# A change to a kernel

A Trainium2 kernel in Tile. Each change is traced through the code before it is run; then its result is given, and at the end why.

## The inputs

From the reference program:

~~~python
kernel_name = 'mk_gnn_preln_d1_gnn_r8_c1a144'
def setup_inputs(seed: int=0):
    np.random.seed(seed)
    _w = jnp.asarray
    def _rec_inputs():
        import jax
        import jax.numpy as jnp
        _gk = jax.random.key(seed)
        x = -0.0005121 + 1.001 * jax.random.normal(jax.random.fold_in(_gk, 1), (12500, 64), jnp.float32)
        _s = jax.random.randint(jax.random.fold_in(_gk, 2), (200000,), 0, 12500, jnp.int32)
        _d = jax.random.randint(jax.random.fold_in(_gk, 3), (200000,), 0, 12500, jnp.int32)
        _loop = jnp.arange(12500, dtype=jnp.int32)
        src = jnp.concatenate([_s, _d, _loop])
        dst = jnp.concatenate([_d, _s, _loop])
        _o = jnp.argsort(dst, stable=True)
        src = src[_o]
        dst = dst[_o]
        edge_attr_32 = -9.77346e-05 + 0.999888 * jax.random.normal(jax.random.fold_in(_gk, 12), (412500, 32), jnp.float32)
        return (x, src, dst, edge_attr_32)
    x, src, dst, edge_attr_32 = _rec_inputs()
    def _L0_gnn_setup():
        import jax, jax.numpy as jnp
        import numpy as np
        N_NODES = 6250
        N_EDGES = 200000
        NODE_DIM = 64
        EDGE_DIM = 32
        UNITS = 64
        def _glorot(key, shape):
            fan_in, fan_out = (shape[0], shape[1])
            lim = jnp.sqrt(6.0 / (fan_in + fan_out))
            return jax.random.uniform(key, shape, jnp.float32, -lim, lim)
        key = jax.random.key(seed)
        ks = jax.random.split(key, 16)
        msg_in = 2 * NODE_DIM + EDGE_DIM
        upd_in = NODE_DIM + UNITS
        return {'node_features': jax.random.normal(ks[0], (N_NODES, NODE_DIM), jnp.float32), 'edge_features': jax.random.normal(ks[1], (N_EDGES, EDGE_DIM), jnp.float32), 'senders': jax.random.randint(ks[2], (N_EDGES,), 0, N_NODES, jnp.int32), 'receivers': jnp.sort(jax.random.randint(ks[3], (N_EDGES,), 0, N_NODES, jnp.int32)), 'W1': _glorot(ks[4], (msg_in, UNITS)), 'b1': jnp.zeros((UNITS,), jnp.float32), 'W2': _glorot(ks[5], (UNITS, UNITS)), 'b2': jnp.zeros((UNITS,), jnp.float32), 'Wa1': _glorot(ks[6], (msg_in, UNITS)), 'ba1': jnp.zeros((UNITS,), jnp.float32), 'Wa2': _glorot(ks[7], (UNITS, 1)), 'ba2': jnp.zeros((1,), jnp.float32), 'Wu1': _glorot(ks[8], (upd_in, UNITS)), 'bu1': jnp.zeros((UNITS,), jnp.float32), 'Wu2': _glorot(ks[9], (UNITS, UNITS)), 'bu2': jnp.zeros((UNITS,), jnp.float32)}
    _L0_gnn_all = _L0_gnn_setup()
    _L0_gnn_in = {k: v for k, v in _L0_gnn_all.items() if k in ('W1', 'b1', 'W2', 'b2', 'Wa1', 'ba1', 'Wa2', 'ba2', 'Wu1', 'bu1', 'Wu2', 'bu2')}
    del _L0_gnn_all
    return {'x': x, 'src': src, 'dst': dst, 'edge_attr_32': edge_attr_32, 'L0_gnn_W1': _L0_gnn_in['W1'], 'L0_gnn_b1': _L0_gnn_in['b1'], 'L0_gnn_W2': _L0_gnn_in['W2'], 'L0_gnn_b2': _L0_gnn_in['b2'], 'L0_gnn_Wa1': _L0_gnn_in['Wa1'], 'L0_gnn_ba1': _L0_gnn_in['ba1'], 'L0_gnn_Wa2': _L0_gnn_in['Wa2'], 'L0_gnn_ba2': _L0_gnn_in['ba2'], 'L0_gnn_Wu1': _L0_gnn_in['Wu1'], 'L0_gnn_bu1': _L0_gnn_in['bu1'], 'L0_gnn_Wu2': _L0_gnn_in['Wu2'], 'L0_gnn_bu2': _L0_gnn_in['bu2']}
~~~

## The kernel

This version passes the check below. Parts that the changes do not touch are left out, as marked.

~~~python
from contextlib import ExitStack
import concourse.bass as bass
import concourse.tile as tile
from concourse import bass_isa, mybir
from concourse._compat import with_exitstack
from concourse.masks import make_identity
F32 = mybir.dt.float32
I32 = mybir.dt.int32
AF = mybir.ActivationFunctionType
ALU = mybir.AluOpType
AX = mybir.AxisListType
ENG = mybir.EngineType
PSUM = bass.MemoryType.PSUM
DRAM = bass.MemoryType.DRAM
P = 128
EP = 128
D = 64
DE = 32
U = 64
C = 2 * U
S1 = U + 1
K = 8
G = 16
R = 32
SHIFT = 8
W = R + SHIFT
WR = 64
H = K // 2
E2 = H * EP
B = 4
ACTS = 6
WINS = 3
NQ = 4
NC = 8
TABLES = 4
RAW = 4
STEP = 24
WARM = 3
ROUND = 12582912.0
WIDE = 128
EPS = 1e-5
NEG = -3.0e38
BIG = 3.0e38
PARTS = [("pair", 4 * C), ("we", C), ("bias", C), ("wu2h", 2 * D), ("wa2", U), ("bu2", D), ("w2b", U), ("wu1a", U), ("wu2", D), ("ba2", 1), ("w_bup", 2 * U), ("bu1", 1)]
HALVED = 3
WHY = "a receiver's number; windows past the last node are padded"
@with_exitstack
def gnn_kernel(ctx: ExitStack, tc: tile.TileContext, n_edges, x, src, dst, dst_row, first, edge,
               weights, out):
    nc = tc.nc
    NB = x.shape[0] // P
    T = src.shape[1]
    NG = T // K
    NP = NB * P
    CB = 14 if NB % 14 == 0 else 2
    full = n_edges // EP
    const = ctx.enter_context(tc.tile_pool(name="const", bufs=1))
    dram = ctx.enter_context(tc.tile_pool(name="dram", bufs=1, space=DRAM))
    ts_d = dram.tile([NP, C], F32, name="ts_d")
    tr_d = dram.tile([NP + WR, C], F32, name="tr_d")
    bu_d = dram.tile([U, NB, P], F32, name="bu_d")
    NT = -(-NB // NC)
    bq_d = dram.tile([NT, P, P // 2 * NC], F32, name="bq_d")
    xb_d = dram.tile([NT, P, NC * D], F32, name="xb_d")
    ident = const.tile([P, P], F32, name="ident")
    make_identity(nc, ident)
    w_all = const.tile([P, sum(n for _, n in PARTS)], F32, name="w_all")
# ... lines 68 to 78 left out
    src_full = const.tile([P, T], I32, name="src_sb")
    src_sb = src_full[:EP]
    base_sb = const.tile([1, NG + 1], I32, name="base_sb")
    iota_w = const.tile([P, 2, W], F32, name="iota_w")
    nc.gpsimd.iota(iota_w, pattern=[[-SHIFT, 2], [1, W]], base=0, channel_multiplier=0,
                   allow_small_or_imprecise_dtypes=True)
    iota_p = const.tile([P, 1], F32, name="iota_p")
# ... lines 86 to 88 left out
    real = const.tile([EP, K], F32, name="real")
# ... lines 90 to 92 left out
    unreal = const.tile([EP, K], F32, name="unreal")
    nc.vector.tensor_scalar(unreal, real, 1.0, BIG, op0=ALU.subtract, op1=ALU.mult)
    zero = const.tile([P, P], F32, name="zero")
    nc.vector.memset(zero, 0.0)
    ones = const.tile([P, P], F32, name="ones")
    nc.vector.memset(ones, 1.0)
    starts = list(range(0, NG - 11, B)) + [NG - 11, NG - 9] + list(range(NG - 7, NG))
    NS = len(starts)
    nmax = const.tile([P, NS + 1], F32, name="nmax")
    nc.vector.memset(nmax[:, 0:1], BIG)
    total = const.tile([P, 1], F32, name="total")
    nc.vector.memset(total, 0.0)
    start = const.tile([P, 2], F32, name="start")
    nc.vector.memset(start[:, 0:1], 0.0)
    nc.vector.memset(start[:, 1:2], BIG)
    bases = const.tile([33, NG + 1], I32, name="bases")
    nc.vector.memset(bases[0:1, NG:], 0)
    nc.vector.memset(bases[32:33, NG:], 0)
    acts = [const.tile([EP, K, S1], F32, name=f"acts{i}") for i in range(ACTS)]
    for a in acts:
        nc.vector.memset(a[:, :, U:S1], 1.0)
    wins = [const.tile([P, 2, 2, C], F32, name=f"wins{i}") for i in range(WINS)]
    for w in wins:
        nc.vector.memset(w, 0.0)
    stack = const.tile([2 * D, C], F32, name="stack")
    w2t = const.tile([U, S1], F32, name="w2t")
    w2u = const.tile([S1, 2, U], F32, name="w2u")
    dloc = const.tile([EP, T], F32, name="dloc")
    bj = const.tile([P, NG, 2], F32, name="bj")
    hT = const.tile([2 * D, NB // 2, P], F32, name="hT")
    far = const.tile([EP, 3], F32, name="far")
    wrong = const.tile([EP, 1], I32, name="wrong")
    gather = ctx.enter_context(tc.tile_pool(name="gather", bufs=6))
    with tc.tile_pool(name="node1", bufs=1) as node1, \
            tc.tile_pool(name="node", bufs=2) as node, \
            tc.tile_pool(name="node_ps", bufs=2, space=PSUM) as node_ps:
        x_v = x.rearrange("(p b) d -> p b d", b=NB)
        nc.sync.dma_start(src_full[:, :RAW * K], src[:, :RAW * K])
        raws = [gather.tile([P, K, C], F32, name="gs").rearrange("p k c -> p (k c)").rearrange(
# ... lines 132 to 140 left out
        for c, n in chunks:
            xc = node.tile([P, CB, D], F32, name="xc", bufs=min(len(chunks), 8))[:, :n, :]
# ... lines 143 to 149 left out
        dst_full = node1.tile([P, T], I32, name="dst_sb")
        nc.sync.dma_start(dst_full, dst)
        dst_sb = dst_full[:EP]
        base_full = node1.tile([P, NG], I32, name="base_p")
# ... lines 154 to 156 left out
        pin = tc.keep_in_program_order
        def windows():
# ... lines 159 to 171 left out
            fall = node1.tile([EP, NG - 1], F32, name="fall")
            pin(nc.vector.tensor_tensor(fall, base_p[:, :NG - 1], base_p[:, 1:], ALU.subtract))
            pin(nc.vector.tensor_reduce(far[:, 2:3], fall, AX.X, ALU.max))
        eps = node1.tile([P, 1], F32, name="eps")
        nc.vector.memset(eps, EPS)
        pin(nc.scalar.activation(node1.tile([P, 1], F32, name="spare"), eps, AF.Sqrt))
        xms, sqs, rstds, hs, tss = ({} for _ in range(5))
        def squares(i):
            subtract(i)
            square(i)
        def subtract(i):
            n = chunks[i][1]
            total = node.tile([P, CB], F32, name="total")[:, :n]
            pin(nc.vector.tensor_reduce(total, xcs[i], AX.X, ALU.add))
            xm = xms[i] = xcs[i]
            pin(nc.vector.scalar_tensor_tensor(xm, total[:, :, None].to_broadcast([P, n, D]), -1.0 / D,
                                               xcs[i], op0=ALU.mult, op1=ALU.add))
        def square(i):
            n = chunks[i][1]
            sq = sqs[i] = node.tile([P, CB, D], F32, name="sq", bufs=3)[:, :n, :]
            pin(nc.scalar.activation(sq, xms[i], AF.Square))
        def totals(i):
            n = chunks[i][1]
            rstd = rstds[i] = node.tile([P, CB], F32, name="rstd")[:, :n]
            pin(nc.vector.tensor_reduce(rstd, sqs.pop(i), AX.X, ALU.add))
        def deviation(i):
            pin(nc.scalar.activation(rstds[i], rstds[i], AF.Sqrt, bias=eps, scale=1.0 / D))
        def normal(i):
            n = chunks[i][1]
            rstd = rstds.pop(i)
            pin(nc.vector.reciprocal(rstd, rstd))
            h = hs[i] = node.tile([P, CB, D], F32, name="h")[:, :n, :]
            pin(nc.vector.scalar_tensor_tensor(h, xms.pop(i), 0.0,
                                               rstd[:, :, None].to_broadcast([P, n, D]),
                                               op0=ALU.max, op1=ALU.mult))
        def transpose(i):
            c, nn = chunks[i]
            h = hs.pop(i)
            pts = []
            for b in range(0, nn, 8):
                n = min(8, nn - b)
                pt = node_ps.tile([P, 4, P], F32, name="pt")
                for k in range(n // 2):
                    pin(nc.tensor.transpose(pt[:, k, :], h[:, b + 2 * k:b + 2 * k + 2, :], ident))
                q = (c + b) // 2
                pin(nc.scalar.copy(hT[:, q:q + n // 2, :], pt[:, :n // 2, :]))
        def rows_of(pn, r, c, m):
            for k in range(m // 2):
                for h in range(2):
                    rows = slice(h * D, (h + 1) * D)
                    pin(nc.tensor.matmul(pn[:, h, k, :], hT[rows, c // 2 + k, :],
                                         w_pair[rows, r, h * C:(h + 1) * C], start=True, stop=True))
        def senders(i, first, last):
            c, nn = chunks[i]
            last = min(last, nn)
            if first == 0:
                tss[i] = node.tile([P, CB, C], F32, name="ts")[:, :nn, :]
            ts = tss[i]
            for b in range(first, last, 8):
                m = min(8, last - b)
                pn = node_ps.tile([P, 2, 4, C], F32, name="pn", bufs=3)
# ... lines 233 to 237 left out
        def products():
            w2t_ps = node_ps.tile([P, 4, P], F32, name="pt")[:U, 0, :S1]
            pin(nc.tensor.transpose(w2t_ps, w2b, ident[:S1, :S1]))
            pin(nc.scalar.copy(w2t, w2t_ps))
            w2u_ps = node_ps.tile([P, 4, P], F32, name="pt")[:S1, 0, :U]
            pin(nc.tensor.matmul(w2u_ps, w2t, wu1a, start=True, stop=True))
            pin(nc.scalar.copy(w2u, w2u_ps[:, None, :].to_broadcast([S1, 2, U])))
            for w in wins:
                for r in range(2):
                    rows = slice(WR + r * DE, WR + (r + 1) * DE)
                    pin(nc.scalar.copy(w[rows, :, r, :], we[rows, None, :].to_broadcast([DE, 2, C])))
        RD = 2 * K
        raw_sum, raw_dev = ([node1.tile([P, RD], F32, name=f"{k}{a}") for a in range(RAW // 2)]
# ... lines 251 to 253 left out
        def raw_center(a):
            pin(nc.vector.tensor_reduce(raw_sum[a], flats[a], AX.X, ALU.add))
            pin(nc.vector.scalar_tensor_tensor(flats[a], raw_sum[a][:, :, None].to_broadcast([P, RD, D]), -1.0 / D,
                                               flats[a], op0=ALU.mult, op1=ALU.add))
            sq = raw_sq[a] = node_ps.tile([P, 2, 4, C], F32, name="pn", bufs=3).rearrange(
                "p h k c -> p (h k c)").rearrange("p (r d) -> p r d", d=D)
            pin(nc.scalar.activation(sq, flats[a], AF.Square))
        def raw_total(a):
            pin(nc.vector.tensor_reduce(raw_dev[a], raw_sq.pop(a), AX.X, ALU.add))
            pin(nc.scalar.activation(raw_dev[a], raw_dev[a], AF.Sqrt, bias=eps, scale=1.0 / D))
        def raw_normal(a):
            pin(nc.vector.reciprocal(raw_dev[a], raw_dev[a]))
            pin(nc.vector.scalar_tensor_tensor(flats[a], flats[a], 0.0, raw_dev[a][:, :, None].to_broadcast([P, RD, D]),
                                               op0=ALU.max, op1=ALU.mult))
        def raw_turn(a):
            for r in range(2):
                pt = node_ps.tile([P, 4, P], F32, name="pt")
                for k in range(4):
                    pin(nc.tensor.transpose(pt[:, k, :], raws[a][:, r, 2 * k:2 * k + 2, :], ident))
                pin(nc.scalar.copy(raws[a][:, r, :, :], pt))
# ... lines 274 to 304 left out
        for c, nn in chunks:
            if c in raw_work:
                raw_work[c]()
            tr = node.tile([P, CB, C], F32, name="tr")[:, :nn, :]
            for b in range(0, nn, 8):
                n = min(8, nn - b)
                pn = node_ps.tile([P, 2, 4, C], F32, name="pn", bufs=3)
# ... lines 312 to 323 left out
def tile_bias(tc, c, first, v, work, ps, bus):
    nc = tc.nc
    pin = tc.keep_in_program_order
    m = min(NC, v["NB"] - c)
    if first:
        bus[c] = work.tile([U, P * NC], F32, name="bu", bufs=1)[:, :P * m]
    elif m <= 4:
        return
    i = 0 if first else 4
    n = min(4, m - i)
    pb = ps.tile([P, 4, P], F32, name="mt")[:, :n // 2, :]
    pin(nc.tensor.matmul(pb, v["w_bup"], v["hT"][:, (c + i) // 2:(c + i + n) // 2, :], start=True, stop=True))
    to = bus[c].rearrange("u (h p b) -> u h p b", h=2, b=m)
    for b in range(i, i + n):
        r = b % 2
        if b >= i + 2 and m // 2 > 1:
            continue
        q = 2 if m // 2 > 1 else 1
        rows = slice(r * U, (r + 1) * U)
        pin(nc.vector.tensor_scalar(
            to[:, :, :, b:b + 2 * q - 1:2],
            pb[rows, (b - i) // 2:(b - i) // 2 + q, :].rearrange("u q (h p) -> u h p q", h=2),
            v["bu1"][rows], None, op0=ALU.add))
def tile_bias_out(tc, c, v, bus):
    m = min(NC, v["NB"] - c)
    for h in range(2):
        tc.nc.sync.dma_start(v["bq_d"][c // NC, h * U:(h + 1) * U, :P // 2 * m],
                             bus[c][:, h * P // 2 * m:(h + 1) * P // 2 * m])
def halves(ap, c, n, h, NB):
    return ap.rearrange("(h p b) d -> h p b d", h=2, b=NB)[h, :, c:c + n, :].rearrange("p (k i) d -> p k (i d)", k=2)
def tile_rest(tc, c, step, v, work, rest):
    nc = tc.nc
    n = min(NC, v["NB"] - c)
    if step == 0:
        xt = rest[c] = work.tile([P, 4 * P], F32, name="xt", bufs=1)[:, :n * D]
        for h in range(2):
            nc.sync.dma_start(xt[:, h * n // 2 * D:(h + 1) * n // 2 * D], halves(v["x"], c, n, h, v["NB"]))
    elif step == 1:
        xv = rest[c].rearrange("p (b d) -> p b d", d=D)
        tc.keep_in_program_order(
            nc.vector.tensor_tensor(xv, xv, v["bu2_r"][:, None, :].to_broadcast([P, n, D]), ALU.add))
    else:
        nc.sync.dma_start(v["xb_d"][c // NC, :, :n * D], rest.pop(c))
def one_pass(tc, n_edges, v):
    nc = tc.nc
    NB, T, NG, NP, NT = (v[k] for k in ("NB", "T", "NG", "NP", "NT"))
# ... lines 370 to 376 left out
    AHEAD = 2
    starts, NS, nmax, total, start, ones, bases, acts, wins, stack, w2u = (
        v[k] for k in ("starts", "NS", "nmax", "total", "start", "ones", "bases", "acts", "wins",
                       "stack", "w2u"))
    batch = [sum(1 for i in starts if i <= g) - 1 for g in range(NG)]
    size = [e - i for i, e in zip(starts, starts[1:] + [NG])]
    pin = tc.keep_in_program_order
    with ExitStack() as ctx:
        keep = ctx.enter_context(tc.tile_pool(name="keep", bufs=1))
        NH = NP // 2
        sums = keep.tile([P, NH + 2 * W], F32, name="sums")
        stand = keep.tile([P, NH + 2 * W], F32, name="stand")
        base_lo, base_hi = bases[0:1], bases[32:33]
        scale = keep.tile([P, NS], F32, name="scale")
        inv = keep.tile([P, 1], F32, name="inv")
        eos = [keep.tile([P, NQ * H * P], F32, name=f"eo{i}") for i in range(2)]
        dbs = keep.tile([P, NQ * H * P], F32, name="dbs")
        hT = v["hT"].rearrange("d b p -> d (b p)")
        with tc.tile_pool(name="work2", bufs=2) as work2, \
                tc.tile_pool(name="small", bufs=3) as small, \
                tc.tile_pool(name="pre_ps", bufs=AHEAD + 1, space=PSUM) as pre_ps, \
                tc.tile_pool(name="one_ps", bufs=1, space=PSUM) as one_ps:
            pes, gss, lgs, ps_, psums, sps, pps, ees, mts, sms = ({} for _ in range(10))
            at_sp, at_lo, at_hi, bus, rest = {}, {}, {}, {}, {}
            tr_w = bass.AP(tensor=tr_d.tensor, offset=tr_d.offset,
                           ap=[[C, NP + WR - SHIFT], [SHIFT * C, 2], [1, C]])
            def registers(g, engine, at, base=base_sb, top=NP - 1):
                n = min(NQ, NG + (base is not base_sb) - g)
                _, regs = nc.values_load_multi_w_load_instructions(
                    base[0:1, g:g + n], engines=[engine], min_val=0, max_val=top,
                    skip_runtime_bounds_check_because=WHY)
                for i in range(n):
                    at[g + i] = regs[i]
            def load(g):
                t = g * K
                if g % NQ == 0:
                    registers(g, ENG.SP, at_sp)
                full = None if g < RAW else gather.tile([P, K, C], F32, name="gs")
                gss[g] = full
                for j in range(0 if g < RAW else K):
                    rows = WIDE if j == 3 else EP
                    nc.gpsimd.indirect_dma_start(
                        out=full[:rows, j, :], out_offset=None, in_=ts_d[:, :],
                        in_offset=bass.IndirectOffsetOnAxis(ap=src_full[:rows, t + j:t + j + 1], axis=0))
                if g % NQ == 0:
                    n = min(NQ, NG - g) * E2
                    eo = eos[g // NQ % 2]
                    i = g // NQ % 2
                    db = dbs[i * WR:(i + 1) * WR].bitcast(I32)
                    for i in range(g, min(g + NQ, NG)):
                        e = slice((i - g) * E2, (i - g + 1) * E2)
                        ees[i] = eo[:, e], db[:, e]
                    nc.sync.dma_start(eo[WR:, :n],
                                      edge[:, g * E2:g * E2 + n])
                    for r in range(2):
                        nc.sync.dma_start(
                            db[r * R:(r + 1) * R, :n],
                            bass.AP(tensor=dst_row.tensor, offset=dst_row[r:r + 1, g * E2:].offset,
                                    ap=[[0, R], [1, n]]))
                eo, db = ees.pop(g)
                win = wins[g % WINS]
                for r in range(2):
                    nc.sync.dma_start(win[r * R:(r + 1) * R, :, r, :],
                                      tr_w[bass.ds(at_sp[g], R), :, :])
                for h in range(2):
                    e = slice(h * E2 // 2, (h + 1) * E2 // 2)
                    pin(nc.vector.tensor_scalar(eo[:WR, e], db[:, e], bj[g // NQ % 2 * WR:(g // NQ % 2 + 1) * WR, g, h:h + 1], None,
                                                op0=ALU.is_equal))
                pe = pes[g] = pre_ps.tile([P, K, C], F32, name="pe")[:EP]
                for q in range(H):
                    pin(nc.tensor.matmul(pe[:, 2 * q:2 * q + 2, :], eo[:, q * EP:(q + 1) * EP],
                                         win[:, q // 2, :, :], start=True,
                                         stop=g >= RAW))
                    if g < RAW:
                        turned = v["raws"][g // 2][:, g % 2].rearrange("p k d -> p (k d)")
                        pin(nc.tensor.matmul(pe[:, 2 * q:2 * q + 2, :], turned[:, q * EP:(q + 1) * EP],
                                             v["w_pair"][:, 0], start=False, stop=True))
            def begin(g):
                gs = gss.pop(g)
                sm = sms[g] = work2.tile([EP, K, C], F32, name="sm", bufs=2)
                if g < RAW:
                    pin(nc.vector.tensor_copy(sm, pes[g]))
                else:
                    pin(nc.vector.tensor_tensor(sm, pes[g], gs, ALU.add))
                pin(nc.scalar.activation(pes[g], sm, AF.Tanh))
            def end(g, then=None):
                s = batch[g]
                if g == starts[s]:
                    lgs[s] = small.tile([EP, B * K], F32, name="lg")
                gs, th = sms.pop(g), pes.pop(g)
                def message():
                    pin(nc.vector.scalar_tensor_tensor(acts[g % ACTS][:, :, 0:U], th[:, :, U:C], 1.0,
                                                       gs[:, :, U:C], op0=ALU.add, op1=ALU.mult))
                if g < NG - 1:
                    message()
                att = th[:, :, 0:U]
                pin(nc.vector.scalar_tensor_tensor(att, th[:, :, 0:U], 1.0, gs[:, :, 0:U],
                                                   op0=ALU.add, op1=ALU.mult))
                pin(nc.vector.tensor_tensor(att, att, wa2[:EP, None, :].to_broadcast([EP, K, U]),
                                            ALU.mult))
                k = (g - starts[s]) * K
                pin(nc.vector.tensor_reduce(lgs[s][:, k:k + K], att, AX.X, ALU.add))
                if then:
                    then()
                if g == starts[s] + size[s] - 1:
                    mts[s] = top(s)
                if g == NG - 1:
                    message()
            def top(s):
                n = size[s] * K
                lg = lgs[s]
                pin(nc.vector.tensor_tensor(lg[:, :n], lg[:, :n], ba2_c[:EP].to_broadcast([EP, n]), ALU.add))
                if s == NS - 1:
                    pin(nc.vector.tensor_tensor(lg[:, n - K:n], lg[:, n - K:n], real, ALU.mult))
                    pin(nc.vector.tensor_tensor(lg[:, n - K:n], lg[:, n - K:n], unreal, ALU.add))
                mx = small.tile([EP, 1], F32, name="mx")
                pin(nc.vector.tensor_reduce(mx, lg[:, :n], AX.X, ALU.max))
                mt = one_ps.tile([P, 4, P], F32, name="mt")[:, 0, :EP]
                pin(nc.tensor.transpose(mt, mx.to_broadcast([EP, P]), ident[:EP, :EP]))
                return mt
            def weigh(s):
                n = size[s] * K
                gm = small.tile([P, 1], F32, name="gm")
                pin(nc.vector.tensor_reduce(gm, mts.pop(s), AX.X, ALU.max, negate=True))
                pin(nc.vector.tensor_tensor(nmax[:, s + 1:s + 2], gm, nmax[:, s:s + 1], ALU.min))
                fall = small.tile([P, 1], F32, name="fall")
                pin(nc.vector.tensor_tensor(fall, nmax[:, s + 1:s + 2], nmax[:, s:s + 1], ALU.subtract))
                pin(nc.scalar.activation(scale[:, s:s + 1], fall, AF.Exp))
                p = ps_[s] = small.tile([EP, B * K], F32, name="p")
                psum = small.tile([EP, 1], F32, name="psum")
                pin(nc.scalar.activation(p[:, :n], lgs.pop(s)[:, :n], AF.Exp, bias=nmax[:EP, s + 1:s + 2],
                                         accum_out=psum))
                psums[s] = psum
            bank = one_ps.tile([P, 4, P], F32, name="sp").rearrange("p k c -> p (k c)")
# ... lines 511 to 513 left out
            def by_node(g):
                k = (g - starts[batch[g]]) * K
                wt = work2.tile([EP, K, W], F32, name="wt")
                p = ps_[batch[g]]
                pin(nc.vector.tensor_tensor(
                    same.rearrange("p (r h) w -> p r h w", r=2), iota_ps[:, :, None, :].to_broadcast([EP, 2, H, W]),
                    dloc[:, g * K:(g + 1) * K].rearrange("p (r h) -> p r h", r=2)[:, :, :, None].to_broadcast(
                        [EP, 2, H, W]), ALU.is_equal))
                pin(nc.vector.tensor_tensor(wt, same, p[:, k:k + K, None].to_broadcast([EP, K, W]), ALU.mult))
                sp = sps[g] = bank[:S1, :W]
                for j in range(K):
                    pin(nc.tensor.matmul(sp, acts[g % ACTS][:, j, :], wt[:, j, :],
                                         start=j == 0, stop=j == K - 1))
            def out_of(g):
                sp = sps[g]
                ss = sps[g] = work2.tile([S1, W], F32, name="ss")
                pin(nc.vector.tensor_copy(ss, sp))
            def project(g):
                pp = pps[g] = one_ps.tile([P, 4, P], F32, name="mt")[:, 0, :W]
                pin(nc.tensor.matmul(pp, w2u.rearrange("s h u -> s (h u)"), sps.pop(g),
                                     start=True, stop=True))
            def put(g, part=None):
                if g % NQ == 0 and g not in at_lo:
                    registers(g, ENG.DVE, at_lo, base_lo, NH + W)
                    registers(g, ENG.DVE, at_hi, base_hi, NH + W)
                s = batch[g]
                for h, at in enumerate((at_lo, at_hi)):
                    rows, cols = slice(h * U, (h + 1) * U), bass.ds(at[g], W)
                    if part != "stand":
                        pp = pps[g]
                        if g == starts[s]:
                            pin(nc.vector.scalar_tensor_tensor(sums[rows, cols], sums[rows, cols],
                                                               scale[rows, s:s + 1], pp[rows],
                                                               op0=ALU.mult, op1=ALU.add))
                        else:
                            pin(nc.vector.tensor_tensor(sums[rows, cols], sums[rows, cols], pp[rows],
                                                        ALU.add))
                    if part != "sums":
                        pin(nc.vector.tensor_copy(stand[rows, cols],
                                                  nmax[rows, s + 1:s + 2].to_broadcast([U, W])))
            assert NB % 2 == 0 and NT <= 13
            bs, xs, spare = {}, {}, {}
            def width(t):
                return min(NC, NB - t * NC)
            def inputs(t):
                n = P // 2 * NC
                if t < 8:
                    i = (t // 4 + (NG - 1) // NQ + 1) % 2
                    bs[t], xs[t] = eos[i][:, t % 4 * n:(t % 4 + 1) * n], hT[:, t * n:(t + 1) * n]
                else:
                    gs = gather.tile([P, K, C], F32, name="gs").rearrange("p k c -> p (k c)")
                    bs[t], xs[t] = gs[:, :n], gs[:, n:]
                m = width(t)
                bs[t], xs[t] = bs[t][:, :P // 2 * m], xs[t][:, :m * D]
                nc.sync.dma_start(bs[t], bq_d[t, :, :P // 2 * m])
                nc.sync.dma_start(xs[t], xb_d[t, :, :m * D])
            at, weighed = [None, None], [0]
            def weigh_upto(s):
                while weighed[0] <= s:
                    weigh(weighed[0])
                    weighed[0] += 1
            def totals(s):
                pin(nc.vector.scalar_tensor_tensor(total[:EP], total[:EP], scale[:EP, s:s + 1], psums.pop(s),
                                                   op0=ALU.mult, op1=ALU.add))
            def sum_up(g):
                one, two = at
                if one is not None:
                    out_of(one)
                yield
                if two is not None:
                    put(two)
                yield
                if one is not None:
                    project(one)
                if g is not None:
                    s = batch[g]
                    weigh_upto(s)
                    if g == starts[s]:
                        totals(s)
                    by_node(g)
                at[:] = g, one
                yield
            for g in range(AHEAD):
                load(g)
            done = 0
            for g in range(NG):
                more = None
                if done <= g - B - 1 or g >= NG - 14 and done < g - 3 or g >= NG - 8 and done < g - 2 or \
                        g >= NG - 6 and done < g - 1 or g >= NG - 4 and done < g:
                    more, done = sum_up(done), done + 1
                if more and g == NG - 1:
                    next(more)
                begin(g)
                if more and g < NG - 1:
                    next(more)
                if g < 4:
# ... lines 610 to 619 left out
                if 0 <= t < NT and r in (1, 5):
                    tile_bias(tc, t * NC, r == 1, v, work2, one_ps, bus)
# ... lines 622 to 625 left out
                end(g)
                if batch[g] and g == starts[batch[g]]:
                    weigh_upto(batch[g] - 1)
                if g in (NG - 15, NG - 9, NG - 7, NG - 5):
                    for _ in sum_up(done):
                        pass
                    done += 1
                    if g == starts[batch[g]] + size[batch[g]] - 1:
                        weigh_upto(batch[g])
                for t in {NG - 5: [0, 1], NG - 4: [2, 3], NG - 2: range(4, NT)}.get(g, []):
                    inputs(t)
                if g == min(30, NG):
                    pin(nc.vector.tensor_reduce(far[:, 0:1], dloc, AX.X, ALU.max))
                    pin(nc.vector.tensor_scalar(far[:, 0:1], far[:, 0:1], -float(R - 1), None,
                                                op0=ALU.add))
                if g == min(40, NG):
                    pin(nc.vector.tensor_reduce(far[:, 1:2], dloc, AX.X, ALU.min, negate=True))
                if g == min(46, NG):
                    worst = small.tile([EP, 1], F32, name="worst", bufs=1)
                    pin(nc.vector.tensor_reduce(worst, far, AX.X, ALU.max))
                    worst_ps = one_ps.tile([P, 4, P], F32, name="mt")[:EP, 0, :EP]
                    pin(nc.tensor.transpose(worst_ps, worst.to_broadcast([EP, EP]), ident[:EP, :EP]))
                if g == min(47, NG):
                    pin(nc.vector.tensor_reduce(worst, worst_ps, AX.X, ALU.max))
                    pin(nc.vector.tensor_scalar(wrong, worst, 0.0, None, op0=ALU.is_gt))
                if 0 <= t < NT:
                    if r == 7:
                        tile_bias_out(tc, t * NC, v, bus)
                    elif r in (0, 3, 6):
                        tile_rest(tc, t * NC, r // 3, v, work2, rest)
            tc.mark_branch_hint_location("again", "LikelyTaken",
                                         engines=[ENG.SP, ENG.DVE, ENG.PE, ENG.Activation])
            def factors():
                fac = stand[:, W:W + NH]
                pin(nc.scalar.activation(fac, fac, AF.Exp, bias=last, scale=-1.0))
            two, one = at[1], at[0]
            end(NG - 1, then=lambda: put(two))
            out_of(one)
            weigh_upto(NS - 1)
            totals(NS - 1)
            project(one)
# ... lines 667 to 672 left out
            free = [work2.tile([P, K, C], F32, name="sm", bufs=2).rearrange("p k c -> p (k c)") for _ in range(2)]
            free.append(hT[:, 8 * P // 2 * NC:8 * P // 2 * NC + K * C])
            uts, outs = ([f[:, i * P // 2 * NC:(i + 1) * P // 2 * NC] for f in free] for i in range(2))
            free_ps = [pre_ps.tile([P, K, C], F32, name="pe").rearrange("p k c -> p (k c)") for _ in range(3)]
            sv, fv = (t[:, W:W + NH].rearrange("f (p b) -> f p b", b=NB) for t in (sums, stand))
            pos = {}
            def first(t):
                n = width(t)
                ut, at = uts[t % 3][:, :P // 2 * n], slice(t * NC, t * NC + n)
                pin(nc.vector.scalar_tensor_tensor(ut.rearrange("u (p b) -> u p b", b=n), sv[:, :, at], inv,
                                                   fv[:, :, at], op0=ALU.mult, op1=ALU.mult))
                pin(nc.gpsimd.tensor_tensor(ut, ut, bs.pop(t), ALU.add))
            def silu(t):
                ut = uts[t % 3][:, :P // 2 * width(t)]
                pin(nc.scalar.activation(ut, ut, AF.Silu))
            def second(t):
                n = width(t) // 2
                uv = uts[t % 3][:, :P * n].rearrange("u (m i) -> u i m", i=n)
                po = pos[t] = free_ps[t % 3][:, :H * 2 * D].rearrange("p (i h d) -> p i h d", h=2, d=D)[:, :n]
                for i in range(n):
                    pin(nc.tensor.matmul(po[:, i, :, :], uv[:, i], wu2h, start=True, stop=True))
            def rest(t):
                n = width(t)
                res = outs[t % 3][:, :n * D]
                rv, xv = (a.rearrange("p (h i d) -> p i h d", h=2, d=D) for a in (res, xs.pop(t)))
                pin(nc.vector.tensor_tensor(rv, pos.pop(t), xv, ALU.add))
                for h in range(2):
                    nc.sync.dma_start(halves(v["out"], t * NC, n, h, NB), res[:, h * n // 2 * D:(h + 1) * n // 2 * D])
            all_ps = one_ps.tile([P, 4, P], F32, name="mt")[:, 0, :]
            pin(nc.tensor.matmul(all_ps[:, 0:1], ones, total, start=True, stop=True))
# ... lines 703 to 707 left out
            put(NG - 1, "sums")
            for t in range(NT + 2):
                if t < NT:
                    first(t)
                if 1 <= t <= NT:
                    silu(t - 1)
                    second(t - 1)
# ... lines 715 to 718 left out
def general(tc, n_edges, v, dst):
    nc = tc.nc
    NB, T, NG, NP, CB, full = (v[k] for k in ("NB", "T", "NG", "NP", "CB", "full"))
# ... lines 722 to 725 left out
    with ExitStack() as ctx:
        keep = ctx.enter_context(tc.tile_pool(name="keep_g", bufs=1))
        act_d = dram.tile([EP, T, S1], F32, name="act_d")
        sum_d = [dram.tile([NP + P, S1], F32, name=f"sum_d{r}") for r in range(TABLES)]
        before = keep.tile([EP, EP], F32, name="before")
        nc.vector.memset(before, 1.0)
        nc.gpsimd.affine_select(before, before, pattern=[[-1, EP]], compare_op=ALU.is_gt, fill=0.0,
                                base=0, channel_multiplier=1)
        spare = keep.tile([EP, 1], F32, name="spare")
        nc.gpsimd.iota(spare, pattern=[[0, 1]], base=NP, channel_multiplier=1,
                       allow_small_or_imprecise_dtypes=True)
        dst_sb = keep.tile([EP, T], I32, name="dst_g")
        nc.sync.dma_start(dst_sb, dst)
        dstf = keep.tile([EP, T], F32, name="dstf")
        nc.vector.tensor_copy(dstf, dst_sb)
        logit = keep.tile([EP, T], F32, name="logit")
        zero = keep.tile([P, 9 * S1], F32, name="zero_g")
# ... lines 743 to 749 left out
        with tc.tile_pool(name="bu_g", bufs=2) as work:
            for t in range(v["NT"]):
                m = min(NC, NB - t * NC)
                raw = work.tile([U, 2, P // 2 * NC], F32, name="raw_g")
                for h in range(2):
                    nc.sync.dma_start(raw[:, h, :P // 2 * m], v["bq_d"][t, h * U:(h + 1) * U, :P // 2 * m])
                bu = work.tile([U, NC, P], F32, name="bu_g")[:, :m, :]
# ... lines 757 to 760 left out
        with tc.tile_pool(name="gather_g", bufs=2) as gather, \
                tc.tile_pool(name="edge_g", bufs=2) as work, \
                tc.tile_pool(name="edge_g_ps", bufs=2, space=PSUM) as edge_ps:
            for g in range(0, T, G):
                ng = min(G, T - g)
                et = work.tile([DE, 2, G // 2 * EP], F32, name="et")
# ... lines 767 to 769 left out
                act = work.tile([EP, G, S1], F32, name="act")
                nc.vector.memset(act[:, :, U:S1], 1.0)
                for k in range(0, ng, K):
                    gs = gather.tile([EP, K, C], F32, name="gs_g")
                    gd = gather.tile([EP, K, C], F32, name="gd_g")
# ... lines 775 to 780 left out
                    pe = edge_ps.tile([P, K, C], F32, name="pe_g")[:EP]
# ... lines 782 to 788 left out
                    att = work.tile([EP, K, U], F32, name="att_g")
# ... lines 790 to 798 left out
        top = keep.tile([P, 1], F32, name="top")
        nc.vector.memset(top, NEG)
        nc.vector.tensor_reduce(top[:EP], logit, AX.X, ALU.max)
        top_all = keep.tile([P, 1], F32, name="top_all")
# ... lines 803 to 805 left out
        total = keep.tile([P, 1], F32, name="total_g")
        nc.vector.memset(total, 0.0)
        nc.vector.tensor_reduce(total[:EP], logit, AX.X, ALU.add)
        inv = keep.tile([P, 1], F32, name="inv_g")
        nc.gpsimd.partition_all_reduce(inv, total, P, bass_isa.ReduceOp.add)
        nc.vector.reciprocal(inv, inv)
        with tc.tile_pool(name="sums_g", bufs=2) as work, \
                tc.tile_pool(name="sums_g_ps", bufs=2, space=PSUM) as sums_ps:
            for g in range(0, T, G):
                ng = min(G, T - g)
                act = work.tile([EP, G, S1], F32, name="act")
                nc.sync.dma_start(act[:, :ng, :], act_d[:, g:g + ng, :])
                for k in range(0, ng, K):
                    t = g + k
                    mine = dstf[:, t:t + K]
                    row = sums_ps.tile([P, K, P], F32, name="row")[:EP, :, :EP]
# ... lines 822 to 824 left out
                    same = work.tile([EP, K, EP], F32, name="same")
                    nc.vector.tensor_tensor(same, row, mine[:, :, None].to_broadcast([EP, K, EP]), ALU.is_equal)
                    weight = work.tile([EP, K, EP], F32, name="weight")
# ... lines 828 to 830 left out
                    later = work.tile([EP, K], F32, name="later")
                    nc.vector.tensor_reduce(later, same, AX.X, ALU.max)
                    away = work.tile([EP, K], F32, name="away")
                    nc.vector.tensor_scalar(away, mine, -1.0, spare, op0=ALU.mult, op1=ALU.add)
                    nc.vector.tensor_tensor(away, away, later, ALU.mult)
                    to = work.tile([EP, K], I32, name="to")
                    nc.vector.tensor_tensor(to, away, mine, ALU.add)
                    ps = sums_ps.tile([P, K, P], F32, name="ps_g")[:EP]
# ... lines 839 to 841 left out
                    sm = work.tile([EP, K, S1], F32, name="sm")
                    nc.scalar.copy(sm, ps[:, :, :S1])
                    for j in range(K):
                        nc.gpsimd.indirect_dma_start(
                            out=sum_d[(t + j) % TABLES][:, :],
                            out_offset=bass.IndirectOffsetOnAxis(ap=to[:, j:j + 1], axis=0),
                            in_=sm[:, j, :], in_offset=None, compute_op=ALU.add)
        x_v = v["x"].rearrange("(p b) d -> p b d", b=NB)
        out_v = v["out"].rearrange("(p b) d -> p b d", b=NB)
        sum_v = [s[:NP, :].rearrange("(p b) f -> p b f", b=NB) for s in sum_d]
        with tc.tile_pool(name="upd_g", bufs=2) as work, \
                tc.tile_pool(name="upd_g_ps", bufs=2, space=PSUM) as upd_ps:
            for c in range(0, NB, CB):
                part = work.tile([P, TABLES, CB, S1], F32, name="part")
# ... lines 856 to 859 left out
                xc = work.tile([P, CB, D], F32, name="xc_g")
                nc.sync.dma_start(xc, x_v[:, c:c + CB, :])
                res = work.tile([P, CB, D], F32, name="res_g")
                for b in range(0, CB, 4):
                    n = min(4, CB - b)
                    pa = upd_ps.tile([S1, 4, P], F32, name="pa")
                    for i in range(n):
                        nc.tensor.transpose(pa[:, i, :], part[:, 0, b + i, :], ident)
                    sT = work.tile([S1, 4, P], F32, name="sT")
                    nc.vector.tensor_copy(sT[:, :n, :], pa[:, :n, :])
                    pg = upd_ps.tile([U, 4, P], F32, name="pg")
                    nc.tensor.matmul(pg[:, :n, :], w2b, sT[:, :n, :], start=True, stop=True)
                    aT = work.tile([U, 4, P], F32, name="aT")
                    nc.vector.tensor_scalar(aT[:, :n, :], pg[:, :n, :], inv[:U], None, op0=ALU.mult)
                    pu = upd_ps.tile([U, 4, P], F32, name="pu_g")
                    nc.tensor.matmul(pu[:, :n, :], wu1a, aT[:, :n, :], start=True, stop=True)
                    uT = work.tile([U, 4, P], F32, name="uT_g")
                    bb = work.tile([U, 4, P], F32, name="bb_g")
# ... lines 878 to 880 left out
                    po = upd_ps.tile([P, 4, D], F32, name="po_g")
# ... lines 882 to 887 left out
_WEIGHTS = ["W1", "b1", "W2", "b2", "Wa1", "ba1", "Wa2", "ba2", "Wu1", "bu1", "Wu2", "bu2"]
def _laid_out(w):
    import numpy as np
    first = np.concatenate([w["Wa1"], w["W1"]], axis=1)
    part = {k: np.zeros((P, n), np.float32) for k, n in PARTS}
    for r in range(2):
        for h in range(2):
            at = (2 * r + h) * C
            part["pair"][h * D:(h + 1) * D, at:at + C] = first[r * D:(r + 1) * D]
    for r in (0, 64, 96):
        part["we"][r:r + DE] = first[2 * D:]
    part["bias"][:] = np.concatenate([w["ba1"], w["b1"]])
    for h in range(2):
        part["wu2h"][h * U:(h + 1) * U, h * D:(h + 1) * D] = w["Wu2"]
    part["wa2"][:] = w["Wa2"].reshape(-1)
    part["bu2"][:] = w["bu2"]
    part["ba2"][:] = w["ba2"]
    for r in range(2):
        part["w_bup"][r * D:(r + 1) * D, r * U:(r + 1) * U] = w["Wu1"][:D]
    part["bu1"][:, 0] = np.tile(w["bu1"], 2)
    part["w2b"][:S1] = np.concatenate([w["W2"], w["b2"][None]])
    part["wu1a"][:U] = w["Wu1"][D:]
    part["wu2"][:U] = w["Wu2"]
    return np.concatenate([part[k] for k, _ in PARTS], axis=1)
def kernel(x, src, dst, edge_attr_32, **weights):
    import numpy as np
    import concourse.bacc as bacc
    from concourse.bass_utils import run_bass_kernel_spmd
    x, src, dst, edge = (np.asarray(a) for a in (x, src, dst, edge_attr_32))
# ... lines 917 to 919 left out
    def padded(a, rows, mode="constant"):
        return np.pad(a, [(0, rows - a.shape[0])] + [(0, 0)] * (a.ndim - 1), mode=mode)
# ... lines 922 to 933 left out
    nc = bacc.Bacc("TRN2", target_bir_lowering=False, num_devices=1)
    args = [nc.dram_tensor(k, v.shape, mybir.dt.from_np(v.dtype), kind="ExternalInput").ap()
            for k, v in arrays.items()]
    out = nc.dram_tensor("out_0_dram", (nb * P, D), F32, kind="ExternalOutput").ap()
# ... lines 938 to 942 left out
~~~

## The check

Each version is built for the chip and then run in the instruction-level simulator with its race detector on. The run must end, and the outputs must be finite and agree with the reference within bounds. A version can fail by a data race, a semaphore race, a deadlock, NaN or inf, wrong values, a read of memory that it has not written, or a refusal by the build. The simulator fills memory that was never written with NaN and refuses most reads of bytes that still belong to an earlier tile. Tile gives a tile its slot at its first write; tiles of one tag take their slots in the order in which the code first writes them, while other ready work may be reordered; a deadlock over slots is found when the kernel is built.

## Change 1, to the kernel above

~~~diff
--- before.py
+++ after.py
@@ -397,6 +397,7 @@
                 tc.tile_pool(name="pre_ps", bufs=AHEAD + 1, space=PSUM) as pre_ps, \
                 tc.tile_pool(name="one_ps", bufs=1, space=PSUM) as one_ps:
             pes, gss, lgs, ps_, psums, sps, pps, ees, mts, sms = ({} for _ in range(10))
+            ths = {}
             at_sp, at_lo, at_hi, bus, rest = {}, {}, {}, {}, {}
             tr_w = bass.AP(tensor=tr_d.tensor, offset=tr_d.offset,
                            ap=[[C, NP + WR - SHIFT], [SHIFT * C, 2], [1, C]])
@@ -453,17 +454,19 @@
                                              v["w_pair"][:, 0], start=False, stop=True))
             def begin(g):
                 gs = gss.pop(g)
-                sm = sms[g] = work2.tile([EP, K, C], F32, name="sm", bufs=2)
+                sm = sms[g] = work2.tile([EP, K, C], F32, name="sm", bufs=3)
                 if g < RAW:
                     pin(nc.vector.tensor_copy(sm, pes[g]))
                 else:
                     pin(nc.vector.tensor_tensor(sm, pes[g], gs, ALU.add))
-                pin(nc.scalar.activation(pes[g], sm, AF.Tanh))
+                th = ths[g] = work2.tile([EP, K, C], F32, name="th", bufs=2)
+                pin(nc.scalar.activation(th, sm, AF.Tanh))
             def end(g, then=None):
                 s = batch[g]
                 if g == starts[s]:
                     lgs[s] = small.tile([EP, B * K], F32, name="lg")
-                gs, th = sms.pop(g), pes.pop(g)
+                gs, th = sms.pop(g), ths.pop(g)
+                pes.pop(g)
                 def message():
                     pin(nc.vector.scalar_tensor_tensor(acts[g % ACTS][:, :, 0:U], th[:, :, U:C], 1.0,
                                                        gs[:, :, U:C], op0=ALU.add, op1=ALU.mult))
@@ -567,6 +570,7 @@
                 bs[t], xs[t] = bs[t][:, :P // 2 * m], xs[t][:, :m * D]
                 nc.sync.dma_start(bs[t], bq_d[t, :, :P // 2 * m])
                 nc.sync.dma_start(xs[t], xb_d[t, :, :m * D])
+            LAST = NG - 15
             at, weighed = [None, None], [0]
             def weigh_upto(s):
                 while weighed[0] <= s:
@@ -598,7 +602,7 @@
             done = 0
             for g in range(NG):
                 more = None
-                if done <= g - B - 1 or g >= NG - 14 and done < g - 3 or g >= NG - 8 and done < g - 2 or \
+                if done <= g - B - 2 or g >= NG - 14 and done < g - 3 or g >= NG - 8 and done < g - 2 or \
                         g >= NG - 6 and done < g - 1 or g >= NG - 4 and done < g:
                     more, done = sum_up(done), done + 1
                 if more and g == NG - 1:
@@ -623,13 +627,15 @@
                     next(more)
                 if g == NG - 1:
                     break
-                end(g)
-                if batch[g] and g == starts[batch[g]]:
-                    weigh_upto(batch[g] - 1)
+                for e in ([g - 1] if 0 < g < LAST else []) + ([g - 1, g] if g == LAST else []) + ([g] if g > LAST else []):
+                    end(e)
+                    if batch[e] and e == starts[batch[e]]:
+                        weigh_upto(batch[e] - 1)
                 if g in (NG - 15, NG - 9, NG - 7, NG - 5):
-                    for _ in sum_up(done):
-                        pass
-                    done += 1
+                    for _ in range(2 if g == NG - 15 else 1):
+                        for _ in sum_up(done):
+                            pass
+                        done += 1
                     if g == starts[batch[g]] + size[batch[g]] - 1:
                         weigh_upto(batch[g])
                 for t in {NG - 5: [0, 1], NG - 4: [2, 3], NG - 2: range(4, NT)}.get(g, []):
@@ -670,7 +676,7 @@
             factors()
             by_node(NG - 1)
             put(one, "sums")
-            free = [work2.tile([P, K, C], F32, name="sm", bufs=2).rearrange("p k c -> p (k c)") for _ in range(2)]
+            free = [work2.tile([P, K, C], F32, name="sm", bufs=3).rearrange("p k c -> p (k c)") for _ in range(2)]
             free.append(hT[:, 8 * P // 2 * NC:8 * P // 2 * NC + K * C])
             uts, outs = ([f[:, i * P // 2 * NC:(i + 1) * P // 2 * NC] for f in free] for i in range(2))
             free_ps = [pre_ps.tile([P, K, C], F32, name="pe").rearrange("p k c -> p (k c)") for _ in range(3)]
~~~

### Trace

1. The diff in order.
- `ths = {}`: a new dictionary.
- `begin`: tag `sm` in `work2` goes from 2 to 3 buffers. A new tag `th`, [128, 8, 128] F32 with 2 buffers, takes the Tanh output instead of PSUM `pes[g]`.
- `end`: `th` comes from `ths`; `pes.pop(g)` only drops the name.
- `LAST = NG - 15`.
- The steady condition for `sum_up` goes from `g - B - 1` to `g - B - 2`.
- `end` runs for g-1 when 0 < g < LAST, for both g-1 and g at LAST, and for g afterwards.
- At NG-15, two `sum_up` calls run instead of one.
- `free` uses `sm` with bufs=3.

2. Sizes. There are 412500 edges. 412500/128 gives 3223 columns, and a multiple of K=8 gives T=3224, NG=403. 12500 nodes over 128 give NB=98, which meets `NB % 14 == 0`, so NT=13, NP=12544 and NH=6272. `starts` has 98 + 2 + 7 = 107 entries, so NS=107. LAST=388, which is itself a batch start.

3. Does the delayed `end` still come before each `weigh_upto` that needs `mts`? In a middle trip, g=4k+6, `done` is 4k, and its batch needs `end(4k+3)`. That ran in trip 4k+4. At g=388, `done`=382 goes first, then `end(387)` and `end(388)`, then `sum_up(383)` and `sum_up(384)`. Batch 384..387 has ended, so `done` becomes 385. Before the change it was 384 in the loop and then 385, so the tail meets the same state. No missing key appears.

4. Ring `acts`, 6 tiles. `message` for g-1 in trip g writes `acts[(g-1) % 6]`, last read by `by_node(g-7)`, which was issued in trip g-1. At 388, `end(388)` reuses the tile of 382, whose `by_node` is issued earlier in that trip. The ring is wide enough.

5. `sm` and `th` lifetimes. In trip g, `begin(g)` writes a new `sm` and `th` while those of g-1 wait for `end(g-1)`. Two of each are live, against 3 and 2 slots. `th` of g-2 was last used in `end(g-2)`, trip g-1, before `begin(g)`. At trip 388 both pending tiles end. All written elements are [EP, K, C], written whole in `begin` before `end` reads them. Both tiles are in SBUF, legal for ScalarE and VectorE. These accesses close.

6. PSUM. `pe` is 4096 bytes, 2 banks, with AHEAD+1=3 buffers: 6 banks. `mt` and `sp` take one each: 8 banks. Nothing grows there.

7. SBUF grows by one `sm` of 4096 and two `th` of 4096: 12288 bytes per partition. Does it still fit? Bytes of the printed `const` tiles:
- `ident` 512, `w_all` 1346*4 = 5384, `src_sb` 12896, `base_sb` 1616, `iota_w` 320: 20728.
- `zero` 512, `ones` 512, `nmax` 432, `bases` 1616: 23800.
- `acts` 6*2080 = 12480, `wins` 3*2048 = 6144: 42424.
- `stack` 512, `w2t` 260, `w2u` 512: 43708.
- `dloc` 12896, `bj` 3224, `hT` 49*128*4 = 25088: 84916.
- `iota_p` 4, `real` and `unreal` 64, `total` 4, `start` 8, `far` 12, `wrong` 4: 85012.
Pool `gather`, entered for the whole kernel, adds 6*4096 = 24576: 109588.

8. Pool `keep`: `sums` and `stand` (6272+80)*4 = 25408 each, 50816; `scale` 428; `inv` 4; `eos` 2*8192 = 16384; `dbs` 8192. That is 75824, running total 185412.

9. Pool `work2` after the change: `sm` 12288, `th` 8192, `wt` 2*1280 = 2560, `ss` 320, `bu` 4096, `xt` 2048: 29504, running total 214916. Pool `small`: `lg` 384, `p` 384, `mx`, `gm`, `fall`, `psum` 48, `worst` 4: 820. Total 215736.

10. The limit. The Trainium skill's SBUF page gives 224 KiB active less 16 KiB descriptor scratch, about 208 KiB = 212992 bytes. 215736 exceeds it by 2744 bytes. Before the change the same sum is 203448, which fits with 9544 spare, consistent with the passing kernel. The sum is a lower bound: tiles in left-out lines, and any padding, only add. `node`, `node1` and the pools of `general` are not open at the same time and were not counted. Narrow tiles such as `base_sb` and `bases` reserve their bytes on all partitions, so counting them is right. All of these pools are open together inside `one_pass`.

11. Tag `mt` in `one_ps`, one buffer. `top(s)` now writes it in trip 4k+4, and `weigh(s)` reads it at the end of trip 4k+5; before, trips 4k+3 and 4k+4. Can `tile_bias`, which takes `mt` before `end`, fall in between? It runs at r in (1, 5). If r is g modulo 8, that is trip 4k+5. Its pinned VectorE read would wait for a matmul whose slot waits for a later pinned VectorE reduce: a cycle. The line that sets `t` and `r` is left out, so this remains possible, not shown.

12. Weighing. The ordering and rings close. The space overrun is forced by printed shapes and does not depend on scheduling; its one soft point is the "about" in the 208 KiB figure. The possible `mt` cycle is second, since it rests on an unseen line and needs a kernel whose pools fit. The forecast is a refusal by the build for lack of SBUF.

Verdict before the run: the build refuses it (chance of passing: 5 in 100).

### Result

The version was refused by the build.

~~~text
ValueError: Not enough space for pool "work2" with 28.8125 kb per partition, max_allocated=0 in MemoryType.SB. There was 26.5 kb per partition left
  Pool allocated at kernel.py:395
  line 945, in kernel: gnn_kernel(tc, e, *args, out)
~~~

## Trying a fix

Steps 9 and 10: `work2` needs 28.8125 kb, 29504 bytes; 26.5 kb remains. Only two `sm` are live, so two slots suffice, saving 4096. Step 11's cycle was likely next: moving `tile_bias` and the `worst_ps` pair one trip later, like `top` and `weigh`, keeps their relative order on `mt`.

~~~diff
--- before.py
+++ after.py
@@ -455,5 +455,5 @@
             def begin(g):
                 gs = gss.pop(g)
-                sm = sms[g] = work2.tile([EP, K, C], F32, name="sm", bufs=3)
+                sm = sms[g] = work2.tile([EP, K, C], F32, name="sm", bufs=2)
                 if g < RAW:
                     pin(nc.vector.tensor_copy(sm, pes[g]))
@@ -622,6 +622,6 @@
                     load(g + AHEAD)
                 t, r = divmod(g - 16, STEP)
-                if 0 <= t < NT and r in (1, 5):
-                    tile_bias(tc, t * NC, r == 1, v, work2, one_ps, bus)
+                if 0 <= t < NT and r in (2, 6):
+                    tile_bias(tc, t * NC, r == 2, v, work2, one_ps, bus)
                 if more:
                     next(more)
@@ -647,10 +647,10 @@
                 if g == min(40, NG):
                     pin(nc.vector.tensor_reduce(far[:, 1:2], dloc, AX.X, ALU.min, negate=True))
-                if g == min(46, NG):
+                if g == min(47, NG):
                     worst = small.tile([EP, 1], F32, name="worst", bufs=1)
                     pin(nc.vector.tensor_reduce(worst, far, AX.X, ALU.max))
                     worst_ps = one_ps.tile([P, 4, P], F32, name="mt")[:EP, 0, :EP]
                     pin(nc.tensor.transpose(worst_ps, worst.to_broadcast([EP, EP]), ident[:EP, :EP]))
-                if g == min(47, NG):
+                if g == min(48, NG):
                     pin(nc.vector.tensor_reduce(worst, worst_ps, AX.X, ALU.max))
                     pin(nc.vector.tensor_scalar(wrong, worst, 0.0, None, op0=ALU.is_gt))
@@ -677,5 +677,5 @@
             by_node(NG - 1)
             put(one, "sums")
-            free = [work2.tile([P, K, C], F32, name="sm", bufs=3).rearrange("p k c -> p (k c)") for _ in range(2)]
+            free = [work2.tile([P, K, C], F32, name="sm", bufs=2).rearrange("p k c -> p (k c)") for _ in range(2)]
             free.append(hT[:, 8 * P // 2 * NC:8 * P // 2 * NC + K * C])
             uts, outs = ([f[:, i * P // 2 * NC:(i + 1) * P // 2 * NC] for f in free] for i in range(2))
~~~

`work2` falls to 25408 bytes against 27136, leaving 1728 for `small`, about 1184 with 32-byte rounding. `begin(g)` reuses the `sm` of g-2, whose `end` came in trip g-1, so no slot cycle follows. The shifted users of `mt` keep their order against the shifted `top` and `weigh`, and `tile_bias_out` at 7 still follows both halves. The risk is an allocation or a timing assumption in a left-out line. A pass is likely. Chance of passing: 80 in 100.

The patched version deadlocked.

~~~text
DeadlockException: Deadlock detected!
Tile gs_29412 (needed by I-29415, InstDMACopy from kernel.py::419) is waiting for a slot of tag 'gs' (without tag= or offset=, a tile's tag is its name) of pool 'gather' (bufs=6); all of that tag's slots are held by gs_28924, gs_29003, gs_29122, gs_29210, gs_29274, gs_29340.
Tile mt_29057 (needed by I-29058, InstMatmult from kernel.py::498) is waiting for a slot of tag 'mt' (without tag= or offset=, a tile's tag is its name) of pool 'one_ps' (bufs=1); all of that tag's slots are held by mt_29037.
If the tiles on a line above must be live at the same time, raise bufs= for their tag or give some of them another tag.
  line 944, in kernel: with tile.TileContext(nc) as tc:
~~~

### A second try, on top of the first

The pools now fit; the first patch mended the space, and a deadlock hidden behind it shows. Line 498 is the transpose of `top`. In trip NG-15 = 388 it belongs to `end(387)`. About twenty instructions earlier `project(381)` took the only `mt`, which `put(381)` releases. Change 1 puts `weigh_upto` after `end(388)` and that `put` later still, in `sum_up(383)`. VectorE's pinned reduce in `weigh` waits for the transpose, which waits for `put(381)`, pinned behind the reduce. The waiting `gs` is a consequence, so `gather` needs no more slots. In other trips a `sum_up` stands between `top` and `weigh`. Trip 388 needs one too: run `sum_up(383)` between `end(387)` and `end(388)`, leaving `sum_up(384)` after them. A second `mt` has no PSUM bank.

~~~diff
--- before.py
+++ after.py
@@ -630,11 +630,14 @@
                 for e in ([g - 1] if 0 < g < LAST else []) + ([g - 1, g] if g == LAST else []) + ([g] if g > LAST else []):
                     end(e)
+                    if g == LAST and e == g - 1:
+                        for _ in sum_up(done):
+                            pass
+                        done += 1
                     if batch[e] and e == starts[batch[e]]:
                         weigh_upto(batch[e] - 1)
                 if g in (NG - 15, NG - 9, NG - 7, NG - 5):
-                    for _ in range(2 if g == NG - 15 else 1):
-                        for _ in sum_up(done):
-                            pass
-                        done += 1
+                    for _ in sum_up(done):
+                        pass
+                    done += 1
                     if g == starts[batch[g]] + size[batch[g]] - 1:
                         weigh_upto(batch[g])
~~~

`put(381)` now precedes `weigh`, so the transpose gets `mt`. `project(382)` then waits for `weigh`'s reduce; the VectorE work before that reduce needs only `by_node(382)` and earlier matmuls, so no cycle returns. `by_node(384)` still follows its weights, and `done` is again 385, the state the tail had before the change. Space is unchanged. A remaining risk is a later fault behind this deadlock, in the tail or the simulated run. Chance of passing: 87 in 100.

The patched version passed the check.

The pass confirms the space cure and the order in trip 388; the patched version was not run on a chip. The patch cures both faults for the check and gives up only the third `sm` slot. Moving `tile_bias` and the `worst_ps` pair rested partly on left-out lines. "In other trips a sum_up stands between" fails for batch 0: `top(0)` runs in trip 4, `weigh(0)` in trip 5, and `sum_up` begins in trip 6, with no earlier `pp` holding `mt`.

## Why change 1 failed

For the refusal, the rule is that a pool must fit in what the open pools leave; the capacity is on the Trainium skill's SBUF page. Before the change `work2` needed 17216 bytes and had 9920 to spare.

For the deadlock, the rule is that a one-buffer tile's last read must not be pinned behind an instruction that waits for the next tile of that tag. Before the change `end(387)` and the `weigh_upto` after `end(388)` fell in different trips, so trip 388's first `sum_up` and its `put` came between them.

On a chip. The build refuses this version, so no program exists and nothing reaches a chip.

The trace in hindsight. The forecast of a refusal was right. Steps 9 and 10 decided it and hold. Step 10's excess of 2744 includes `small`; at `work2` the trace's sums give 1924 against the real 2368.

Step 11 looked at `mt` only for `tile_bias`. The line that sets its trips is left out of the kernel above but stands in the first patch's context, `t, r = divmod(g - 16, STEP)`, and it puts r in (1, 5) in trips of the form 4k+5, as step 11 feared; no run tested that cycle. The cycle that a run did show is on the same tag, between `top`, `put` and `weigh` in trip 388, from printed lines. Step 3 lists the order of that trip but checks it only for missing keys and for `done`, not for who holds `mt`. So the sentence of step 12 that the ordering and rings close is false. The patched version has `sum_up(383)` between the two `end` calls.

To carry over. When a change moves a result from PSUM to a new SBUF tag or deepens a ring, add up in bytes all pools open together, against 224 KiB less the descriptor scratch. When it also delays a read by a trip, check every other user of each one-buffer tag in between, above all in the trip where the delay ends and two calls run together.
